# Two-layer block: top-k graph mixing, mixture of experts, attention, quantized feed-forward

A Trainium2 kernel in raw Bass, and a series of changes to it. Each change is traced through the code, then its result is given.

The kernel keeps its working set in SBUF, much of it in views that share the tensor `big`, and each engine runs its own instruction stream ordered by the named semaphores in `S`. The first layer builds a top-k adjacency per batch and sends tokens through a mixture of experts, while the second layer's weight products are prepared per head and per pair in the order of `HEADS_OF` and `PAIRS_OF`. Attention then runs over eight head pairs. In the final feed-forward the scalar engine quantizes each of the eight token tiles, the tensor engine transposes and multiplies them, and the vector engine scales the products and updates `x_sb`. The transposed hidden tile goes from `psb[5]` into one of two slots of `qguT`, and `qb2T_ps`, `qb2T_ok` and `yd_ps` count the transposes, the copies and the down projections.

## The inputs

The reference program's inputs, by name, type and shape:

~~~text
x: float32 [4, 256, 256]
ctx_512: float32 [4, 256, 64]
L0_xattn_Wq: float32 [64, 64]
L0_xattn_Wk: float32 [64, 64]
L0_xattn_gamma_raw: float32 []
L0_ffn_router_w: float32 [256, 8]
L0_ffn_gate_w: float32 [8, 256, 512]
L0_ffn_up_w: float32 [8, 256, 512]
L0_ffn_down_w: float32 [8, 512, 256]
L1_xattn_Wq: float32 [2048, 256]
L1_xattn_w_kc_q: float32 [16, 128, 192]
L1_xattn_w_kc_kv: float32 [16, 128, 64]
L1_xattn_W_qr: float32 [16, 192, 64]
L1_xattn_W_kr: float32 [16, 64, 64]
L1_xattn_Wo: float32 [256, 2048]
L1_ffn_w_gate: float32 [1024, 256]
L1_ffn_w_up: float32 [1024, 256]
L1_ffn_w_down: float32 [256, 1024]
~~~

## The kernel

This version passes the check below. Parts that the changes do not touch are left out, as marked.

~~~python
from contextlib import ExitStack
import concourse.bass as bass
from concourse import mybir
from concourse.alu_op_type import AluOpType as ALU
F32 = mybir.dt.float32
BF16 = mybir.dt.bfloat16
U32 = mybir.dt.uint32
I32 = mybir.dt.int32
ACT = mybir.ActivationFunctionType
AX = mybir.AxisListType.X
P = 128
B, N, D = 4, 256, 256
T = B * N // P
HALVES = N // P
C = D // P
DC = 64
TOPK = max(1, int(N * 0.3))
ROUNDS = -(-TOPK // 8)
E, I = 8, 512
SLOTS = T + E - 1
HEADS, HK, QD, R = 16, 128, 192, 64
PAIRS = HEADS // 2
QH = QD // 2
FI = 1024
MAGIC = 1.5 * 2.0 ** 23
LN_EPS = 1e-5
Q_EPS = 1e-5
LOWEST = -3.0e38
ON_DVE = 3
HEADS_OF = (range(0, 6), range(6, 11), range(11, HEADS), ())
PAIRS_OF = ((), (0, 1, 2), (3, 4, 5, 6), (7,))
def program(nc, x, ctx, w0q, w0k, gamma, router, gate_w, up_w, down_w, w1q, kcq, kckv, wqr, wkr, wo,
            fg, fu, fd, rope_q, rope_k, out, moe_in, moe_out):
    es = ExitStack()
    with es:
        def sb(name, shape, dt=F32):
            return es.enter_context(nc.sbuf_tensor(name, shape, dt))
        def sem(name):
            return es.enter_context(nc.semaphore(name))
        big = sb("big", [P, 3 * 8192])
        gate_sb = big[:, 0:8192].rearrange("p (e c i) -> p e c i", e=E, c=C)
        up_sb = big[:, 8192:16384].rearrange("p (e c i) -> p e c i", e=E, c=C)
        down_sb = big[:, 16384:24576].rearrange("p (e c i) -> p e c i", e=E, c=I // P)
        w1q_sb = big[:, 0:4096].rearrange("p (h m) -> p h m", h=HEADS)
        kcq_sb = big[:, 4096:7168].rearrange("p (h q) -> p h q", h=HEADS)
        wo_sb = big[:, 8192:12288].rearrange("p (c n) -> p c n", c=C)
        kckv_sb = big[:, 12288:13312].rearrange("p (h d) -> p h d", h=HEADS)
        woT_sb = big[:, 13312:14336].rearrange("p (b h m) -> p b h m", b=2, h=2)
        sim = big[:, 16384:18432].rearrange("p (t m) -> p t m", t=T)
        sig = big[:, 18432:20480].rearrange("p (t m) -> p t m", t=T)
        adj = big[:, 20480:22528].rearrange("p (t m) -> p t m", t=T)
        left = big[:, 22528:23040].rearrange("p (b m) -> p b m", b=2)
        asum = big[:, 23040:23552].rearrange("p (b m) -> p b m", b=2)
        ctx_sb = big[:, 23552:24064].rearrange("p (t d) -> p t d", t=T)
        rT = big[:, 24064:24576].rearrange("p (c n) -> p c n", c=C)
        ctxT_all = big[:, 0:8192].rearrange("p (a n) -> p a n", a=PAIRS)
        cosq = big[:, 8192:8960]
        sinq = big[:, 8960:9728]
        m1 = big[:, 16384:17920].rearrange("p (b j n) -> p b j n", b=2, j=3)
        m2 = big[:, 17920:19456].rearrange("p (b j n) -> p b j n", b=2, j=3)
        roped = big[:, 19456:20992].rearrange("p (b j n) -> p b j n", b=2, j=3)
        probsT = big[:, 20992:22016].rearrange("p (k g n) -> p k g n", k=2, g=4)
        qrT = big[:, 22016:22528].rearrange("p (b n) -> p b n", b=2)
        yg = big[:, 0:2048].rearrange("p (t m) -> p t m", t=T)
        kr_all = sb("kr_all", [P, PAIRS, T * P])
        a_all = sb("a_all", [P, PAIRS, C, 2 * QD])
        m_all = sb("m_all", [P, PAIRS, D])
        x_sb = sb("x_sb", [P, T, D])
        ln_sb = sb("ln_sb", [P, T, D])
        lnT = sb("lnT", [P, C, T * P])
        bufA = sb("bufA", [P, T * P])
        bufB = sb("bufB", [P, T * P])
        ctxT = bufA[0:DC, :]
        kvrT = bufB[0:DC, :]
        uT = lnT[0:DC, 0, :]
        wkr_sb = lnT[0:DC, 1, :]
        kvr = sb("kvr", [P, T, DC])
        krope = sb("krope", [P, 2, HALVES, DC])
        ktmp = ln_sb[:, 0:2, :].rearrange("p a m -> p (a m)").rearrange("p (t d) -> p t d", t=T)
        w0q_sb = sb("w0q_sb", [DC, DC])
        w0k_sb = sb("w0k_sb", [DC, DC])
        g_sb = sb("g_sb", [DC, DC])
        router_sb = sb("router_sb", [P, C, E])
        ident = sb("ident", [P, P])
        identb = sb("identb", [P, P], BF16)
        tri = sb("tri", [P, P], BF16)
        ones = sb("ones", [P, P])
        onesb = sb("onesb", [P, P], BF16)
        zero = sb("zero", [P, D])
        m8 = sb("m8", [P, 2, 8])
        spare = sb("spare", [P, 1])
        stats = sb("stats", [P, T, 6])
        mv = sb("mv", [P, T, 2])
        rstd = sb("rstd", [P, T])
        veps = sb("veps", [P, T])
        neghalf = sb("neghalf", [P, T])
        gam = sb("gam", [P, 4])
        route = sb("route", [P, T, E])
        top = sb("top", [P, T])
        first = sb("first", [P, T])
        eq = sb("eq", [P, T, E])
        onehot = sb("onehot", [P, T, E], BF16)
        eminus = sb("eminus", [P, E])
# ... lines 104 to 130 left out
        FCHUNKS = B * (PAIRS - 2)
        FW = 3 * FI * D // P // FCHUNKS
# ... lines 133 to 142 left out
        qgub = big[:, 11264:11776].bitcast(BF16)
        qguT = big[:, 22528:23552].bitcast(BF16).rearrange("p (b n) -> p b n", b=2)
        fsum = sb("fsum", [P, 3])
        fscale = sb("fscale", [P, 3])
# ... lines 147 to 152 left out
        psum = es.enter_context(nc.psum_tensor("psum", [P, 8, 512], F32))
        ps = [psum[:, i, :] for i in range(8)]
        psb = [ps[i].bitcast(BF16) for i in range(8)]
        names = """x_in0 x_in1 ctx_in w0_in gam_in router_in rope_k_in wkr_in w1q_in kcq_in wo_in kckv_in
            gate_in up_in down_in zero_out ident_ok masks_ok kvr_ok  ctxT_ps ctxT_ok g_ps g_ok uT_ps uT_ok
# ... lines 158 to 165 left out
            fw_in0 fw_in1 fw_in2 fsum_ok ftot_ps fscale_ok fround_ok fclip_ok fq_ok fT_ps fT_ok fT_ok2 stat3_ok gu_ok rstd3_ok
            s_ok  qb_ok qbT_ps qbT_ok g2_ps u2_ps silu2_ok s2_ok  qb2_ok qb2T_ps qb2T_ok
            yd_ps x4_ok""".split()
        S = {n: sem(n) for n in names}
        def link(eng, name, count, ins):
            count[0] += 1
            ins.then_inc(S[name], 1)
            eng.wait_ge(S[name], count[0])
        CTXT_BANK, UT_BANK = (0, 1, 3, 4), (2, 0, 1, 3)
        def o_bank(t):
            return t if t < 2 else 7
        def adjT_bank(b):
            return 7 if b == B - 1 else 2
        def past(s, k):
            return s >= k if isinstance(s, int) else True
        def all_pairs(eng, body):
            body(0, 0)
            with eng.Fori(0, (PAIRS - 2) // 2) as g:
                body(g * 2 + 1, 1)
                body(g * 2 + 2, 0)
            body(PAIRS - 1, 1)
# ... lines 187 to 216 left out
            def slot_in(j, s):
                sp.dma_start(xs[:, j, :], moe_in[bass.ds(s * P, P), :]).then_inc(S[f"xs_in{j}"], 16)
            def slot_out(s, n):
                sp.wait_ge(S["ys_ok"], s + 1)
                sp.dma_start(moe_out[bass.ds(s * P, P), :], ys[:, n, :]).then_inc(S[f"ys_out{n}"], 16)
# ... lines 222 to 235 left out
            def pair_weights(p):
                a, b = (wqr[bass.ds(p * 2 + g, 1), :, :].rearrange("a (f q) r -> (a q) f r", f=2) for g in range(2))
                rest = P - QH
                for dst, src in ((wqr_sb[0:QH, 0:2, 0:R], a), (wqr_sb[QH:P, 0:2, R:2 * R], b[0:rest]),
                                 (wqr_sb[0:P // 2, 2, R:2 * R], b[rest:QH, 0]), (wqr_sb[P // 2:P, 2, R:2 * R], b[rest:QH, 1])):
                    sp.dma_start(dst, src).then_inc(S["wqr_in"], 16)
# ... lines 242 to 286 left out
            def inv_std(t, k=1):
                link(pool, "pool_step", n, pool.tensor_scalar(veps[:, t:t + k], mv[:, t:t + k, 1], LN_EPS, None, ALU.add))
                return pool.tensor_tensor(rstd[:, t:t + k], veps[:, t:t + k], neghalf[:, t:t + k], ALU.pow)
            pool.wait_ge(S["gam_ok"], 2)
            def base(b):
                for t in (2 * b, 2 * b + 1):
                    pool.wait_ge(S["stat_ok"], t + 1)
                    link(pool, "pool_step", n, inv_std(t))
                    link(pool, "pool_step", n, pool.tensor_scalar(ln_sb[:, t, :], x_sb[:, t, :], mv[:, t, 0:1],
                                                                  rstd[:, t:t + 1], ALU.subtract, ALU.mult))
                    link(pool, "pool_step", n, pool.tensor_scalar(ln_sb[:, t, :], ln_sb[:, t, :], gam[:, 2:3], None, ALU.mult))
                    pool.tensor_tensor(x_sb[:, t, :], x_sb[:, t, :], ln_sb[:, t, :], ALU.add).then_inc(S["base_ok"], 1)
# ... lines 299 to 330 left out
            def stage_keys(s, p, b):
                if past(s, 2):
                    pool.wait_ge(S["score_ps"], s - 1)
                pool.tensor_copy(krs[:, b % 2, :], kr_all[:, bass.ds(p, 1), b * N:(b + 1) * N].rearrange("p a n -> p (a n)"))\
                    .then_inc(S["krs_ok"], 1)
# ... lines 336 to 351 left out
        def _(act):
            n = [0]
            def context_T(b):
                act.wait_ge(S["ctxT_ps"], b + 1)
                act.copy(ctxT[:, b * N:(b + 1) * N], ps[CTXT_BANK[b]][0:DC, 0:N]).then_inc(S["ctxT_ok"], 1)
# ... lines 357 to 380 left out
            def router(b):
                act.wait_ge(S["lnT_ps"], b + 1)
                act.copy(rT, ps[2].rearrange("p (c n) -> p c n", c=C)).then_inc(S["lnT_ok"], 1)
                act.wait_ge(S["logit_ps"], b + 1)
                act.activation(route[:, 2 * b:2 * b + 2, :], ps[2][:, 0:2 * E].rearrange("p (t e) -> p t e", t=2),
                               ACT.Sigmoid).then_inc(S["route_ok"], 1)
            for b in range(B):
                for h in HEADS_OF[b]:
# ... lines 389 to 393 left out
                    else:
                        rest = P - QH
                        act.copy(tiles[:, :, :, QH:P], w[:, :, :, 0:rest])
                        act.copy(a_all[:, h // 2, :, 2 * P:3 * P].rearrange("p c (f q) -> p c f q", f=2), w[:, :, :, rest:QH])\
                           .then_inc(S["a_ok"], 1)
                for a in PAIRS_OF[b]:
                    for i in range(2):
                        act.wait_ge(S["kr_ps"], 2 * a + i + 1)
# ... lines 402 to 411 left out
            def tokens_T(s, n2, free):
                act.wait_ge(S["xsT_ps"], s + 1)
                if free is not None:
                    act.wait_ge(S["up_ps"], free)
                act.copy(xsT[:, n2, :], ps[4][:, 0:D]).then_inc(S["xsT_ok"], 1)
            def silu(s, n2, ring):
                act.wait_ge(S["gate_ps"], s + 1)
                if ring:
                    act.wait_ge(S["hid_ok"], s - 1)
                act.activation(silu_g[:, n2, :], ps[n2][:, :], ACT.Silu).then_inc(S["silu_ok"], 1)
            def hidden_T(s, n2, ring):
                act.wait_ge(S["hidT_ps"], s + 1)
                if ring:
                    act.wait_ge(S["y_ps"], s - 1)
                act.copy(hidT[:, n2, :], ps[5][:, :]).then_inc(S["hidT_ok"], 1)
            def y_out(s, n2, landed):
                act.wait_ge(S["y_ps"], s + 1)
                if landed is not None:
                    act.wait_ge(S[f"ys_out{n2}"], landed)
                act.copy(ys[:, n2, :], ps[6][:, 0:D]).then_inc(S["ys_ok"], 1)
            act.wait_ge(S["scat_out"], 16 * T)
            def step(s, n2, landed):
                silu(s, n2, past(s, 2))
                if past(s, 1):
                    hidden_T(s - 1, 1 - n2, past(s, 3))
                if not (isinstance(s, int) and s == SLOTS - 1):
                    tokens_T(s + 1, 1 - n2, s if past(s, 1) else None)
                if past(s, 1):
                    y_out(s - 1, 1 - n2, landed)
            tokens_T(0, 0, None)
            for s in range(3):
                step(s, s % 2, None)
            with act.Fori(0, (SLOTS - 5) // 2) as g:
                for j in range(2):
                    step(g * 2 + (3 + j), (1 + j) % 2, g * 16 + 16)
            for s in range(SLOTS - 2, SLOTS):
                step(s, s % 2, 16 * ((s - 1) // 2))
            hidden_T(SLOTS - 1, (SLOTS - 1) % 2, True)
            y_out(SLOTS - 1, (SLOTS - 1) % 2, 16 * ((SLOTS - 1) // 2))
            act.activation(spare[:, :], neghalf[:, 0:1], ACT.Exp)
            for b in range(B):
                act.wait_ge(S["ln2T_ps"], b + 1)
                act.copy(lnT[:, :, b * N:(b + 1) * N], ps[(4, 7)[b % 2]].rearrange("p (c m) -> p c m", c=C)).then_inc(S["ln2T_ok"], 1)
            def small_queries_T(s, n2):
                act.wait_ge(S["qr_ps"], s + 1)
                if past(s, 2):
                    act.wait_ge(S["score_ps"], s - 1)
                act.copy(qrT[:, n2, :], ps[2][:, 0:N]).then_inc(S["qrT_ok"], 1)
            def exponentials(s, n2):
                if past(s, 2):
                    act.wait_ge(S["probT_ps1"], s - 1)
                    act.wait_ge(S["rsum_ok"], s * 2 - 2)
                for g in range(4):
                    if g % 2 == 0:
                        act.wait_ge(S["nmax_ok"], s * 2 + (g // 2 + 1))
                    act.activation(probs[:, n2, g, :], ps[4 + g // 2][:, (g % 2) * N:(g % 2 + 1) * N], ACT.Exp,
                                   bias=nmax[:, n2, g:g + 1], accum_out=psums[:, n2, g:g + 1]).then_inc(S["exp_ok"], 1)
            def pair_context_T(s, p, b):
                act.wait_ge(S["ctxT2_ps"], s + 1)
                act.copy(ctxT_all[:, bass.ds(p, 1), b * N:(b + 1) * N].rearrange("p a n -> p (a n)"),
                         ps[3][:, 0:N]).then_inc(S["ctxT2_ok"], 1)
            small_queries_T(0, 0)
            def body(p, odd):
                for b in range(B):
                    s = p * B + b
                    first, final = (isinstance(p, int) and p == k for k in (0, PAIRS - 1))
                    exponentials(s, b % 2)
                    if past(s, 1):
                        pair_context_T(s - 1, p - (1 if b == 0 else 0), (b - 1) % B)
                    if not (final and b == B - 1):
                        small_queries_T(s + 1, (b + 1) % 2)
                    if not isinstance(p, int):
                        act.wait_ge(S["fscale_ok"], 1)
                        at = bass.ds((s - B) * FW, FW)
                        act.activation(fraw[:, at], fraw[:, at], ACT.Copy, scale=finvs[:, bass.ds(s - B, 1)], bias=MAGIC)\
                           .then_inc(S["fround_ok"], 1)
                    act.wait_ge(S["probT_ps0"], s + 1)
                    if past(s, 1):
                        act.wait_ge(S["ctxT2_ps"], s)
                    act.copy(probsT[:, 0].rearrange("p g n -> p (g n)"), ps[6]).then_inc(S["probT_ok0"], 1)
                    if first and b < 3:
                        act.wait_ge(S[f"fw_in{b}"], 16)
                        if b:
                            act.wait_ge(S["fsum_ok"], b)
                        act.activation(fabs, fraw[:, b * 2048:(b + 1) * 2048], ACT.Abs, accum_out=fsum[:, b:b + 1]).then_inc(S["fsum_ok"], 1)
                    if not isinstance(p, int):
                        act.wait_ge(S["fclip_ok"], s - (B - 1))
                        act.activation(fq[:, at], fraw[:, at], ACT.Copy, bias=-MAGIC).then_inc(S["fq_ok"], 1)
            all_pairs(act, body)
            pair_context_T(PAIRS * B - 1, PAIRS - 1, B - 1)
            for k in range(0, 6, 2):
                act.wait_ge(S["fT_ps"], k + 1)
                act.copy(fT[:, k // 2, (k % 2) * FI:(k % 2 + 1) * FI], psb[2 + k][:, :]).then_inc(S["fT_ok"], 1)
            def quantize(src, f32, b16, scale, ready, t, free, done):
                act.wait_ge(S[ready], t + 1)
                if t:
                    act.wait_ge(S[done], t)
                link(act, "act_step", n, act.activation(f32, src, ACT.Copy, scale=scale, bias=MAGIC))
                if t:
                    act.wait_ge(S[free], t)
                act.activation(b16, f32, ACT.Copy, bias=-MAGIC).then_inc(S[done], 1)
            def silu_gate(t):
                act.wait_ge(S["g2_ps"], t + 1)
                if t >= 2:
                    act.wait_ge(S["gu_ok"], t - 1)
                act.activation(silu2[:, t % 2, :], psum[:, 0:2, :].rearrange("p a n -> p (a n)"), ACT.Silu,
                               scale=outs[:, t, 0:1]).then_inc(S["silu2_ok"], 1)
            for t in range(-2, T + 1):
                if t + 2 < T:
                    quantize(ln_sb[:, t + 2, :], qtok, qtokb, qinv[:, 0, t + 2:t + 3], "s_ok", t + 2, "qbT_ps", "qb_ok")
                if 1 <= t <= T - ON_DVE:
                    act.wait_ge(S["qb2T_ps"], t)
                    if t >= 3:
                        act.wait_ge(S["yd_ps"], t - 2)
                    act.copy(qguT[:, (t - 1) % 2, :], psb[5][:, :]).then_inc(S["qb2T_ok"], 1)
                if t + 2 < T:
                    act.wait_ge(S["qbT_ps"], t + 3)
                    if t >= 0:
                        act.wait_ge(S["u2_ps"], t + 1)
                    act.copy(qtokT[:, t % 2, :], psb[4][:, 0:D]).then_inc(S["qbT_ok"], 1)
                if 0 <= t + 1 < T:
                    silu_gate(t + 1)
                if 0 <= t < T:
                    quantize(gu[:, t % 2, :], qgu, qgub, qinv[:, 1, t:t + 1], "s2_ok", t, "qb2T_ps", "qb2_ok")
        @block.vector
        def _(dve):
            n = [0]
            def moments(t, done):
                link(dve, "dve_step", n, dve.bn_stats(stats[:, t, :], x_sb[:, t, :]))
                dve.bn_aggr(mv[:, t, :], stats[:, t, :]).then_inc(S[done], 1)
            for t in range(T):
                if t % 4 == 0:
                    dve.wait_ge(S[f"x_in{t // 4}"], 16)
                moments(t, "stat_ok")
            def top_k(b):
                dve.wait_ge(S["sim_ok"], 2 * b + 2)
                if b:
                    dve.wait_ge(S["adj_ok"], 2 * b)
                at = [None, None]
                for r in range(ROUNDS):
                    for i in range(2):
                        if at[i]:
                            dve.wait_ge(S["dve_step"], at[i])
                        src = sim[:, 2 * b + i, :] if r == 0 else left[:, i, :]
                        dve.max(out=m8[:, i, :], in_=src).then_inc(S["dve_step"], 1)
                        n[0] += 1
                        at[i] = n[0]
                    if r < ROUNDS - 1:
                        for i in range(2):
                            dve.wait_ge(S["dve_step"], at[i])
                            src = sim[:, 2 * b + i, :] if r == 0 else left[:, i, :]
                            dve.match_replace(out=left[:, i, :], in_to_replace=m8[:, i, :], in_values=src,
                                              imm_value=LOWEST).then_inc(S["dve_step"], 1)
                            n[0] += 1
                            at[i] = n[0]
                    if b and r == 5:
                        new_x(b - 1)
                    if b and r == 8:
                        normalize(b - 1)
                dve.wait_ge(S["sig_ok"], b + 1)
                for i in range(2):
                    dve.wait_ge(S["dve_step"], at[i])
                    t = 2 * b + i
                    kth = (TOPK - 1) % 8
                    dve.scalar_tensor_tensor(out=adj[:, t, :], in0=sim[:, t, :], scalar=m8[:, i, kth:kth + 1],
                                             in1=sig[:, t, :], op0=ALU.is_ge, op1=ALU.mult).then_inc(S["adj_ok"], 1)
            def new_x(b):
                dve.wait_ge(S["adjT_ps"], b + 1)
                dve.wait_ge(S["base_ok"], 2 * b + 2)
                dve.wait_ge(S["gam_ok"], 2)
                dve.wait_ge(S["adj_ok"], 2 * b + 2)
                for i in range(2):
                    t = 2 * b + i
                    link(dve, "dve_step", n, dve.tensor_tensor(asum[:, i, :], ps[adjT_bank(b)][:, i * N:(i + 1) * N], adj[:, t, :], ALU.add))
                for i in range(2):
                    t = 2 * b + i
                    dve.scalar_tensor_tensor(out=x_sb[:, t, :], in0=asum[:, i, :], scalar=gam[:, 3:4],
                                             in1=x_sb[:, t, :], op0=ALU.mult, op1=ALU.add).then_inc(S["x1_ok"], 1)
                for i in range(2):
                    t = 2 * b + i
                    dve.wait_ge(S["x1_ok"], t + 1)
                    moments(t, "stat1_ok")
            def normalize(b):
                dve.wait_ge(S["rstd_ok"], b + 1)
                for t in (2 * b, 2 * b + 1):
                    dve.tensor_scalar(ln_sb[:, t, :], x_sb[:, t, :], mv[:, t, 0:1], rstd[:, t:t + 1],
                                      ALU.subtract, ALU.mult).then_inc(S["ln_ok"], 1)
# ... lines 599 to 604 left out
            def te(a):
                return a.unsqueeze(2).to_broadcast([P, T, E])
            def over_t(a):
                return a.unsqueeze(1).to_broadcast([P, T, E])
# ... lines 609 to 633 left out
            def hidden(s, n2, ring):
                dve.wait_ge(S["silu_ok"], s + 1)
                dve.wait_ge(S["up_ps"], s + 1)
                if ring:
                    dve.wait_ge(S["hidT_ps"], s - 1)
                dve.tensor_tensor(hid[:, n2, :], ps[2 + n2][:, :], silu_g[:, n2, :], ALU.mult).then_inc(S["hid_ok"], 1)
# ... lines 640 to 657 left out
            def normalize_batch(b):
                dve.wait_ge(S["rstd2_ok"], b + 1)
                for t in (2 * b, 2 * b + 1):
                    ins = dve.tensor_scalar(ln_sb[:, t, :], x_sb[:, t, :], mv[:, t, 0:1], rstd[:, t:t + 1], ALU.subtract, ALU.mult)
                ins.then_inc(S["ln2_ok"], 1)
            def rope_products(s, n2):
                dve.wait_ge(S["qbig_ps0"], s + 1)
                if past(s, 2):
                    dve.wait_ge(S["roped_ok"], s - 1)
                for dst, tab in ((m1, cosq), (m2, sinq)):
                    ins = dve.tensor_tensor(dst[:, n2, 0:2].rearrange("p j n -> p (j n)"), ps[0], tab[:, 0:2 * N], ALU.mult)
                ins.then_inc(S["rope_mul0"], 1)
            def rope_products_rest(s, n2):
                dve.wait_ge(S["qbig_ps1"], s + 1)
                dve.tensor_tensor(m1[:, n2, 2, :], ps[1][:, 0:N], cosq[:, 2 * N:3 * N], ALU.mult)
                up, dn = slice(0, P // 2), slice(P // 2, P)
                for i, o in ((up, dn), (dn, up)):
                    ins = dve.tensor_tensor(m2[o, n2, 2, :], ps[1][i, 0:N], sinq[i, 2 * N:3 * N], ALU.mult)
                ins.then_inc(S["rope_mul1"], 1)
            def stage_query_weights(p, odd):
                if past(p, 2):
                    dve.wait_ge(S["qbig_ps1"], p * B - B)
                for c in range(C):
                    ins = dve.tensor_copy(a_st[odd][c], a_all[:, bass.ds(p, 1), c, :].rearrange("p a n -> p (a n)"))
                ins.then_inc(S["astage_ok"], 1)
# ... lines 683 to 703 left out
                        dve.wait_ge(S["exp_ok"], s * 4 - 4)
                    for g in range(2):
                        dve.tensor_reduce(nmax[:, n2, 2 * g:2 * g + 2], ps[4 + g].rearrange("p (t n) -> p t n", t=2),
                                          AX, ALU.max, negate=True).then_inc(S["nmax_ok"], 1)
                    if not (last and b >= B - 2):
                        rope_products(s + 2, n2)
                    if b == 0 and not last:
                        stage_query_weights(p + 1, 1 - odd)
                    for i in range(2):
                        h = slice(2 * i, 2 * i + 2)
                        dve.wait_ge(S["exp_ok"], s * 4 + (2 * i + 2))
                        dve.reciprocal(rsum[:, n2, h], psums[:, n2, h]).then_inc(S["rsum_ok"], 1)
                        dve.wait_ge(S["rsum_ok"], s * 2 + (i + 1))
                        dve.tensor_tensor(probs[:, n2, h, :], probs[:, n2, h, :],
                                          rsum[:, n2, h].unsqueeze(2).to_broadcast([P, 2, N]), ALU.mult).then_inc(S["probs_ok"], 1)
                    if not (last and b >= B - 2):
                        rope_products_rest(s + 2, n2)
                    if isinstance(p, int) and p == 0 and b == B - 1:
                        dve.wait_ge(S["ftot_ps"], 1)
                        link(dve, "dve_step", n, dve.tensor_scalar(fscale[:, :], ps[3][:, N:N + 3], 1.0 / (FI * D), Q_EPS, ALU.mult, ALU.add))
                        link(dve, "dve_step", n, dve.reciprocal(finv[:, :], fscale[:, :]))
                        dve.tensor_copy(finvs[:, :].rearrange("p (w c) -> p w c", w=3),
                                        finv[:, :].unsqueeze(2).to_broadcast([P, 3, FCHUNKS // 3])).then_inc(S["fscale_ok"], 1)
                    if not isinstance(p, int):
                        dve.wait_ge(S["fround_ok"], s - (B - 1))
                        at = bass.ds((s - B) * FW, FW)
                        dve.tensor_scalar(fraw[:, at], fraw[:, at], MAGIC + 1.0, MAGIC - 1.0, ALU.min, ALU.max).then_inc(S["fclip_ok"], 1)
                    dve.wait_ge(S["probT_ps1"], s + 1)
                    if past(s, 1):
                        dve.wait_ge(S["ctxT2_ps"], s)
                    dve.tensor_copy(probsT[:, 1].rearrange("p g n -> p (g n)"), ps[7]).then_inc(S["probT_ok1"], 1)
            all_pairs(dve, body)
            def add_attention(t):
                dve.wait_ge(S["o_ps"], t + 1)
                dve.tensor_tensor(x_sb[:, t, :], x_sb[:, t, :], ps[o_bank(t)][:, 0:D], ALU.add).then_inc(S["x3_ok"], 1)
                dve.wait_ge(S["x3_ok"], t + 1)
                moments(t, "stat3_ok")
            def row_scale(k, t):
                link(dve, "dve_step", n, dve.tensor_scalar(qs[:, k, t:t + 1], amax[:, k, t:t + 1], 1.0 / 127.0, Q_EPS, ALU.mult, ALU.add))
                dve.reciprocal(qinv[:, k, t:t + 1], qs[:, k, t:t + 1])
                w = slice(0, 2) if k == 0 else slice(2, 3)
                return dve.tensor_scalar(outs[:, t, w], fscale[:, w], qs[:, k, t:t + 1], None, ALU.mult)
            def scale_tokens(t):
                dve.wait_ge(S["rstd3_ok"], t + 1)
                link(dve, "dve_step", n, dve.tensor_scalar(ln_sb[:, t, :], x_sb[:, t, :], mv[:, t, 0:1], rstd[:, t:t + 1],
                                                           ALU.subtract, ALU.mult))
                link(dve, "dve_step", n, dve.tensor_reduce(amax[:, 0, t:t + 1], ln_sb[:, t, :], AX, ALU.max, apply_absolute_value=True))
                row_scale(0, t).then_inc(S["s_ok"], 1)
            def hidden(t):
                dve.wait_ge(S["silu2_ok"], t + 1)
                dve.wait_ge(S["u2_ps"], t + 1)
                dve.scalar_tensor_tensor(
                    out=gu[:, t % 2, :], in0=psum[:, 2:4, :].rearrange("p a n -> p (a n)"), scalar=outs[:, t, 1:2],
                    in1=silu2[:, t % 2, :], op0=ALU.mult, op1=ALU.mult).then_inc(S["gu_ok"], 1)
                dve.wait_ge(S["gu_ok"], t + 1)
                link(dve, "dve_step", n, dve.tensor_reduce(amax[:, 1, t:t + 1], gu[:, t % 2, :], AX, ALU.max, apply_absolute_value=True))
                row_scale(1, t).then_inc(S["s2_ok"], 1)
            def last_x(t):
                dve.wait_ge(S["yd_ps"], t + 1)
                dve.scalar_tensor_tensor(out=x_sb[:, t, :], in0=ps[6][:, 0:D], scalar=outs[:, t, 2:3],
                                         in1=x_sb[:, t, :], op0=ALU.mult, op1=ALU.add).then_inc(S["x4_ok"], 1)
            add_attention(0)
            add_attention(1)
            scale_tokens(0)
            for k in range(1, 6, 2):
                dve.wait_ge(S["fT_ps"], k + 1)
                dve.tensor_copy(fT[:, k // 2, (k % 2) * FI:(k % 2 + 1) * FI], psb[2 + k][:, :]).then_inc(S["fT_ok2"], 1)
            for t in range(-1, T + 2):
                if t + 2 < T:
                    scale_tokens(t + 2)
                if 0 <= t < T:
                    hidden(t)
                if T - ON_DVE < t <= T:
                    dve.wait_ge(S["qb2T_ps"], t)
                    dve.wait_ge(S["yd_ps"], t - 2)
                    dve.tensor_copy(qguT[:, (t - 1) % 2, :], psb[5][:, :]).then_inc(S["qb2T_ok"], 1)
                if t >= 2:
                    last_x(t - 2)
                if t + 3 < T:
                    add_attention(t + 3)
        @block.tensor
        def _(pe):
            pe.wait_ge(S["w0_in"], 32)
            pe.matmul(ps[2][0:DC, 0:DC], w0q_sb[:, :], w0k_sb[:, :], start=True, stop=True).then_inc(S["g_ps"], 1)
            pe.wait_ge(S["ident_ok"], 2)
            pe.wait_ge(S["ctx_in"], 16)
            for b in range(B):
                for i in range(HALVES):
                    mm = pe.transpose(ps[CTXT_BANK[b]][0:DC, i * P:(i + 1) * P], ctx_sb[:, 2 * b + i, :], ident[:, :])
                mm.then_inc(S["ctxT_ps"], 1)
            pe.wait_ge(S["g_ok"], 1)
            for b in range(B):
                pe.wait_ge(S["ctxT_ok"], b + 1)
                pe.matmul(ps[UT_BANK[b]][0:DC, 0:N], g_sb[:, :], ctxT[:, b * N:(b + 1) * N], start=True, stop=True)\
                  .then_inc(S["uT_ps"], 1)
                pe.wait_ge(S["uT_ok"], b + 1)
                for t in (2 * b, 2 * b + 1):
                    if t >= 3:
                        pe.wait_ge(S["sim_ok"], t - 2)
                    pe.matmul(ps[5 + t % 3][:, 0:N], uT[:, t * P:(t + 1) * P], ctxT[:, b * N:(b + 1) * N],
                              start=True, stop=True).then_inc(S["sim_ps"], 1)
            pe.wait_ge(S["kvr_ok"], B)
            for t in range(T):
                mm = pe.transpose(ps[t // 4][0:DC, (t % 4) * P:(t % 4 + 1) * P], kvr[:, t, :], ident[:, :])
            mm.then_inc(S["kvrT_ps"], 1)
            pe.wait_ge(S["kvrT_ok"], 2)
            pe.wait_ge(S["w1q_in"], 16)
            pe.wait_ge(S["kcq_in"], 16)
            def query_weights(h):
                if h >= 2:
                    pe.wait_ge(S["a_ok"], h - 1)
                for c in range(C):
                    mm = pe.matmul(ps[h % 2][:, c * QD:(c + 1) * QD], w1q_sb[:, h, c * P:(c + 1) * P], kcq_sb[:, h, :],
                                   start=True, stop=True)
                mm.then_inc(S["a_ps"], 1)
            def keys(a):
                for i in range(2):
                    if a:
                        pe.wait_ge(S["kr_ok"], 2 * a - 1 + i)
                    pe.matmul(ps[3 + i][:, :], wkr_sb[:, a * P:(a + 1) * P], kvrT[:, 512 * i:512 * i + 512],
                              start=True, stop=True).then_inc(S["kr_ps"], 1)
            def out_weights_T(a):
                if a >= 2:
                    pe.wait_ge(S["woT_ok"], a - 1)
                for g in range(2):
                    for c in range(C):
                        at = g * D + c * P
                        mm = pe.transpose(ps[5 + a % 2][:, at:at + P], wo_sb[:, c, (2 * a + g) * HK:(2 * a + g + 1) * HK], ident[:, :])
                mm.then_inc(S["woT_ps"], 1)
            def out_weights(a):
                pe.wait_ge(S["woT_ok"], a + 1)
                if a:
                    pe.wait_ge(S["m_ok"], a)
                for g in range(2):
                    mm = pe.matmul(ps[7][g * DC:(g + 1) * DC, 0:D], kckv_sb[:, 2 * a + g, :], woT_sb[:, a % 2, g, :],
                                   start=True, stop=True)
                mm.then_inc(S["m_ps"], 1)
            def router(b):
                if b == 0:
                    pe.wait_ge(S["router_in"], 16)
                pe.wait_ge(S["ln_ok"], 2 * b + 2)
                if b:
                    pe.wait_ge(S["route_ok"], b)
                for c in range(C):
                    for i in range(HALVES):
                        at = c * N + i * P
                        mm = pe.transpose(ps[2][:, at:at + P], ln_sb[:, 2 * b + i, c * P:(c + 1) * P], ident[:, :])
                mm.then_inc(S["lnT_ps"], 1)
# ... lines 852 to 870 left out
            for b in range(B):
                for h in HEADS_OF[b]:
                    query_weights(h)
                for a in PAIRS_OF[b]:
                    keys(a)
                    if a == 0:
# ... lines 877 to 901 left out
            def expert_of(s):
                at = slot_e[0:1, s:s + 1] if isinstance(s, int) else slot_e[0:1, bass.ds(s, 1)]
                return pe.value_load(at, min_val=0, max_val=E - 1)
            def tokens_in(s, j, landed, ring):
                pe.wait_ge(S[f"xs_in{j}"], landed)
                if ring:
                    pe.wait_ge(S["xsT_ok"], s)
                for c in range(C):
                    mm = pe.transpose(ps[4][:, c * P:(c + 1) * P], xs[:, j, c * P:(c + 1) * P], ident[:, :])
                mm.then_inc(S["xsT_ps"], 1)
            def project(s, n2, e, w, bank, done):
                for c in range(C):
                    mm = pe.matmul(ps[bank][:, :], xsT[:, n2, c * P:(c + 1) * P],
                                   w[:, bass.ds(e, 1), c, :].rearrange("p a i -> p (a i)"),
                                   start=(c == 0), stop=(c == C - 1))
                mm.then_inc(S[done], 1)
            def gate(s, n2, e, ring):
                pe.wait_ge(S["xsT_ok"], s + 1)
                if ring:
                    pe.wait_ge(S["silu_ok"], s - 1)
                project(s, n2, e, gate_sb, n2, "gate_ps")
            def up(s, n2, e, ring):
                if ring:
                    pe.wait_ge(S["hid_ok"], s - 1)
                project(s, n2, e, up_sb, 2 + n2, "up_ps")
            def hidden_T(s, n2, ring):
                pe.wait_ge(S["hid_ok"], s + 1)
                if ring:
                    pe.wait_ge(S["hidT_ok"], s)
                for c in range(I // P):
                    mm = pe.transpose(ps[5][:, c * P:(c + 1) * P], hid[:, n2, c * P:(c + 1) * P], ident[:, :])
                mm.then_inc(S["hidT_ps"], 1)
# ... lines 934 to 1072 left out
            for w in range(3):
                for k in range(2):
                    if (w, k) == (0, 1):
                        pe.wait_ge(S["ctxT2_ok"], PAIRS * B)
                    for j in range(8):
# ... lines 1078 to 1081 left out
                        at += w * FI * D // P
                        mm = pe.transpose(psb[2 + 2 * w + k][:, j * P:(j + 1) * P], fq[:, at:at + P], identb[:, :])
                    mm.then_inc(S["fT_ps"], 1)
            def hidden_T2(t):
                pe.wait_ge(S["qb2_ok"], t + 1)
                if t:
                    pe.wait_ge(S["qb2T_ok"], t)
                for c in range(FI // P):
                    mm = pe.transpose(psb[5][:, c * P:(c + 1) * P], qgub[:, c * P:(c + 1) * P], identb[:, :])
                mm.then_inc(S["qb2T_ps"], 1)
            def tokens_T2(t):
                pe.wait_ge(S["qb_ok"], t + 1)
                if t:
                    pe.wait_ge(S["qbT_ok"], t)
                for c in range(C):
                    mm = pe.transpose(psb[4][:, c * P:(c + 1) * P], qtokb[:, c * P:(c + 1) * P], identb[:, :])
                mm.then_inc(S["qbT_ps"], 1)
            def gate_up(t):
                pe.wait_ge(S["qbT_ok"], t + 1)
                for w, bank, done, free in ((wgT, 0, "g2_ps", "silu2_ok"), (wuT, 2, "u2_ps", "gu_ok")):
                    if t:
                        pe.wait_ge(S[free], t)
                    for i in range(2):
                        for c in range(C):
                            mm = pe.matmul(ps[bank + i][:, :], qtokT[:, t % 2, c * P:(c + 1) * P], w[:, c, i * 512:(i + 1) * 512],
                                           start=(c == 0), stop=(c == C - 1))
                    mm.then_inc(S[done], 1)
            def down2(t):
                pe.wait_ge(S["qb2T_ok"], t + 1)
                if t:
                    pe.wait_ge(S["x4_ok"], t)
                for c in range(FI // P):
                    mm = pe.matmul(ps[6][:, 0:D], qguT[:, t % 2, c * P:(c + 1) * P], wdT[:, c, :],
                                   start=(c == 0), stop=(c == FI // P - 1))
                mm.then_inc(S["yd_ps"], 1)
            for t in range(-1, T + 1):
                if t + 3 < T:
# ... lines 1119 to 1132 left out
def _rope(length, dim):
    import numpy as np
    inv = (1.0 / np.power(np.float32(10000.0), np.arange(0, dim, 2, dtype=np.float32) / np.float32(dim))).astype(np.float32)
    f = np.arange(length, dtype=np.float32)[:, None] * inv[None, :]
    sin, cos = np.repeat(np.sin(f), 2, axis=-1), np.repeat(np.cos(f), 2, axis=-1)
    sin[:, :dim // 2] *= -1
    return cos, sin
def _rope_queries():
    import numpy as np
    cos, sin = _rope(N, QD)
    sin = np.roll(sin, QH, axis=-1)
    low = np.concatenate([np.arange(QH), np.arange(QH)])
    dims = np.stack([low[:P], low[:P] + QH, np.concatenate([low[P:], low[P:] + QH])])
    return np.ascontiguousarray(np.stack([t.T[dims].transpose(1, 0, 2).reshape(P, 3 * N) for t in (cos, sin)]), np.float32)
_INS = ['x', 'ctx_512', 'L0_xattn_Wq', 'L0_xattn_Wk', 'L0_xattn_gamma_raw', 'L0_ffn_router_w', 'L0_ffn_gate_w',
        'L0_ffn_up_w', 'L0_ffn_down_w', 'L1_xattn_Wq', 'L1_xattn_w_kc_q', 'L1_xattn_w_kc_kv', 'L1_xattn_W_qr',
        'L1_xattn_W_kr', 'L1_xattn_Wo', 'L1_ffn_w_gate', 'L1_ffn_w_up', 'L1_ffn_w_down']
def kernel(**inputs):
# ... lines 1151 to 1156 left out
    for name in _INS:
# ... lines 1158 to 1161 left out
        args.append(nc.dram_tensor(f"in_{name}_dram", a.shape, _mybir.dt.from_np(a.dtype), kind="ExternalInput").ap())
    for name, a in (("rope_q", _rope_queries()), ("rope_k", _np.stack(_rope(N, DC)))):
        arrays[f"in_{name}_dram"] = a
        args.append(nc.dram_tensor(f"in_{name}_dram", a.shape, _mybir.dt.float32, kind="ExternalInput").ap())
    args.append(nc.dram_tensor("out_0_dram", (B, N, D), _mybir.dt.float32, kind="ExternalOutput").ap())
    for name in ("moe_in", "moe_out"):
        args.append(nc.dram_tensor(name, (SLOTS * P, D), _mybir.dt.float32, kind="Internal").ap())
# ... lines 1169 to 1172 left out
~~~

## The check

Each version is built for the chip and then run in the instruction-level simulator with its race detector on. The run must end, and the outputs must be finite and agree with the reference within bounds. A version can fail by a data race (a PSUM bank conflict among them), a semaphore race, a deadlock, NaN or inf, wrong values, a read of memory that it has not written, or a refusal by the build. The simulator fills memory that was never written with NaN and refuses most reads of bytes that still belong to an earlier tile.

## Change 1, to the kernel above

~~~diff
--- before.py
+++ after.py
@@ -26,9 +26,8 @@
 LN_EPS = 1e-5
 Q_EPS = 1e-5
 LOWEST = -3.0e38
-ON_DVE = 3
 HEADS_OF = (range(0, 6), range(6, 11), range(11, HEADS), ())
-PAIRS_OF = ((), (0, 1, 2), (3, 4, 5, 6), (7,))
+PAIRS_OF = ((), (0, 1, 2), (3, 4, 5), (6, 7))
 def program(nc, x, ctx, w0q, w0k, gamma, router, gate_w, up_w, down_w, w1q, kcq, kckv, wqr, wkr, wo,
             fg, fu, fd, rope_q, rope_k, out, moe_in, moe_out):
     es = ExitStack()
@@ -519,7 +518,7 @@
             for t in range(-2, T + 1):
                 if t + 2 < T:
                     quantize(ln_sb[:, t + 2, :], qtok, qtokb, qinv[:, 0, t + 2:t + 3], "s_ok", t + 2, "qbT_ps", "qb_ok")
-                if 1 <= t <= T - ON_DVE:
+                if t >= 1:
                     act.wait_ge(S["qb2T_ps"], t)
                     if t >= 3:
                         act.wait_ge(S["yd_ps"], t - 2)
@@ -773,10 +772,6 @@
                     scale_tokens(t + 2)
                 if 0 <= t < T:
                     hidden(t)
-                if T - ON_DVE < t <= T:
-                    dve.wait_ge(S["qb2T_ps"], t)
-                    dve.wait_ge(S["yd_ps"], t - 2)
-                    dve.tensor_copy(qguT[:, (t - 1) % 2, :], psb[5][:, :]).then_inc(S["qb2T_ok"], 1)
                 if t >= 2:
                     last_x(t - 2)
                 if t + 3 < T:
~~~

The change drops `ON_DVE` and the vector engine's copies into `qguT`, gives the scalar engine every copy with `t >= 1`, and moves pair 6 to the last batch in `PAIRS_OF`. Two things are to be checked: whether `qb2T_ok` reaches every count that `hidden_T2` and `down2` wait for, and whether the engines that walk `PAIRS_OF` keep a matching order for pair 6's buffers and banks.

The scalar engine's loop takes `t` from -2 to 8, since `T` is 8, so `if t >= 1:` issues copies for `t` = 1 to 8: eight increments of `qb2T_ok`. `hidden_T2` waits for counts 1 to 7 and `down2` for 1 to 8. The copy at `t` waits for `qb2T_ps` at `t`, and from `t` = 3 for `yd_ps` at `t - 2`. That count comes from `down2(t - 3)`, the last reader of slot `(t - 1) % 2`, which needs copy `t - 2` and, from `t` = 4, `last_x(t - 4)`, both of earlier steps. Every count up to 8 therefore arrives.

The tensor and scalar engines index the same `PAIRS_OF[b]`, and its tuples, joined, read 0 to 7 with pair 6 now in batch 3. The waits count by `a`: `keys(6)` waits for `kr_ok` at 11 and 12 and raises `kr_ps` to 13 and 14, the counts the scalar engine awaits for pair 6. `out_weights(7)` waits for `m_ok` at 7, so pair 6 has left bank 7 first. Pair 6 keeps its order on both engines.

Verdict: it passes the check.

Result: the version passed the check.

## Change 2, on top of change 1

~~~diff
--- before.py
+++ after.py
@@ -503,8 +503,6 @@
                 act.copy(fT[:, k // 2, (k % 2) * FI:(k % 2 + 1) * FI], psb[2 + k][:, :]).then_inc(S["fT_ok"], 1)
             def quantize(src, f32, b16, scale, ready, t, free, done):
                 act.wait_ge(S[ready], t + 1)
-                if t:
-                    act.wait_ge(S[done], t)
                 link(act, "act_step", n, act.activation(f32, src, ACT.Copy, scale=scale, bias=MAGIC))
                 if t:
                     act.wait_ge(S[free], t)
~~~

The change removes from `quantize` the wait on `S[done]` that preceded the activation writing `f32`. Two things are to be checked: whether the previous read of `qtok` is ordered before its next write by the wait on `qbT_ps`, and whether the previous read of `qgu` is ordered before its next write, for every `t`, by the scalar engine's wait on `qb2T_ps`.

`quantize` for token tile `u` runs in the scalar engine's iteration `u - 2` and writes `qtok`. One iteration earlier, before the copy into `qtokT`, the same engine executed `act.wait_ge(S["qbT_ps"], t + 3)` with `t` = `u - 3`, a wait for count `u`. `tokens_T2(u - 1)` raises that count after waiting for `qb_ok` at `u`, the increment on the activation that read `qtok` for tile `u - 1`. The Trainium skill's page on PSUM states that an increment attached to an engine instruction fires at its completion. The old read is finished before the new write, for `u` = 1 to 7.

`qgu` is written in iterations `t` = 0 to 7. For `t` = 1 to 7 the copy branch, under `if t >= 1:`, comes before that write in the iteration and waits for `qb2T_ps` at `t`. `hidden_T2(t - 1)` raises it after waiting for `qb2_ok` at `t`, which the read of `qgu` for tile `t - 1` increments. Tile 0 has no earlier read. Every write of `qgu` therefore follows the read before it.

Verdict: it passes the check.

Result: the version passed the check.

## Change 3, to the kernel above

~~~diff
--- before.py
+++ after.py
@@ -26,7 +26,7 @@
 LN_EPS = 1e-5
 Q_EPS = 1e-5
 LOWEST = -3.0e38
-ON_DVE = 3
+ON_DVE = 0
 HEADS_OF = (range(0, 6), range(6, 11), range(11, HEADS), ())
 PAIRS_OF = ((), (0, 1, 2), (3, 4, 5, 6), (7,))
 def program(nc, x, ctx, w0q, w0k, gamma, router, gate_w, up_w, down_w, w1q, kcq, kckv, wqr, wkr, wo,
@@ -504,8 +504,6 @@
                 act.copy(fT[:, k // 2, (k % 2) * FI:(k % 2 + 1) * FI], psb[2 + k][:, :]).then_inc(S["fT_ok"], 1)
             def quantize(src, f32, b16, scale, ready, t, free, done):
                 act.wait_ge(S[ready], t + 1)
-                if t:
-                    act.wait_ge(S[done], t)
                 link(act, "act_step", n, act.activation(f32, src, ACT.Copy, scale=scale, bias=MAGIC))
                 if t:
                     act.wait_ge(S[free], t)
~~~

The change sets `ON_DVE` to 0 and removes from `quantize` the wait on `S[done]` that preceded the activation writing `f32`. Two things are to be checked: whether another wait on the scalar engine orders each read of `qgu` and `qtok` before the next write, and whether the two `ON_DVE` conditions together cover each copy into `qguT` exactly once.

With `ON_DVE` at 0 the scalar engine's branch `if 1 <= t <= T - ON_DVE:` is taken for `t` = 1 to 8, and it stands ahead of the `quantize` of `gu` in the iteration. Its `act.wait_ge(S["qb2T_ps"], t)` needs `hidden_T2(t - 1)`, which waits for `qb2_ok` at `t`, the increment of the activation that read `qgu` for tile `t - 1`. Tiles 1 to 7 of `qgu` are thus written after the previous read has completed. For `qtok`, tile `u` is written in iteration `u - 2`; iteration `u - 3` waited for `qbT_ps` at `u`, raised by `tokens_T2(u - 1)` behind `qb_ok` at `u`, the increment of the previous read. Both buffers stay ordered.

The vector engine's condition `if T - ON_DVE < t <= T:` becomes 8 < `t` <= 8 and selects nothing. The scalar engine's eight copies raise `qb2T_ok` from 0 to 8, and `down2(7)` waits for 8. Each tile reaches slot `(t - 1) % 2` of `qguT` once, behind `yd_ps` at `t - 2` from `t` = 3.

Verdict: it passes the check.

Result: the version passed the check.

## Change 4, on top of change 1

~~~diff
--- before.py
+++ after.py
@@ -26,8 +26,9 @@
 LN_EPS = 1e-5
 Q_EPS = 1e-5
 LOWEST = -3.0e38
+ON_DVE = 1
 HEADS_OF = (range(0, 6), range(6, 11), range(11, HEADS), ())
-PAIRS_OF = ((), (0, 1, 2), (3, 4, 5), (6, 7))
+PAIRS_OF = ((), (0, 1, 2), (3, 4, 5, 6), (7,))
 def program(nc, x, ctx, w0q, w0k, gamma, router, gate_w, up_w, down_w, w1q, kcq, kckv, wqr, wkr, wo,
             fg, fu, fd, rope_q, rope_k, out, moe_in, moe_out):
     es = ExitStack()
@@ -518,7 +519,7 @@
             for t in range(-2, T + 1):
                 if t + 2 < T:
                     quantize(ln_sb[:, t + 2, :], qtok, qtokb, qinv[:, 0, t + 2:t + 3], "s_ok", t + 2, "qbT_ps", "qb_ok")
-                if t >= 1:
+                if 1 <= t <= T - ON_DVE:
                     act.wait_ge(S["qb2T_ps"], t)
                     if t >= 3:
                         act.wait_ge(S["yd_ps"], t - 2)
~~~

The change defines `ON_DVE = 1`, bounds the scalar engine's copy into `qguT` by `1 <= t <= T - ON_DVE`, and returns pair 6 to the third batch in `PAIRS_OF`. Two things are to be checked: whether the engines that walk `PAIRS_OF` agree on the order of pair 6, and whether some engine issues every increment of `qb2T_ok` that `down2` waits for.

The tensor and scalar engines both index `PAIRS_OF[b]`, whose tuples in sequence still read 0 to 7. Batch 2 now ends with pair 6: `keys(6)` raises `kr_ps` to 13 and 14, and the scalar engine awaits 13 and 14 in that same batch. Pair 7 follows in batch 3 with 15 and 16, so the engines agree there.

`T - ON_DVE` is 7, so the scalar engine copies into `qguT` for `t` = 1 to 7 and `qb2T_ok` ends at 7; iteration `t` = 8 fails the condition. The version it starts from had taken the vector engine's copies out, so that loop goes from `hidden(t)` to `last_x(t - 2)`. `hidden_T2(7)` waits for 7, passes, and leaves the last hidden tile in `psb[5]`.

`down2(7)` then waits for `qb2T_ok` at 8 and finds 7. `yd_ps` stays at 7 while `last_x(7)` waits for 8, and `x4_ok` stays at 7. The vector engine waits on the tensor engine, which waits for a copy the scalar engine's finished loop did not issue: a deadlock.

Verdict: it deadlocks.

Result: the version deadlocked.

~~~text
DeadlockException: Deadlock detected!
simulate(): machine quiescent with 6 timeline(s) still parked — deadlock:
  The program has branches, so an instruction said to be still to come may never run.
  Core 0: PE is stuck at I-5511 (EventSemaphore, just before kernel.py:1110): qb2T_ok (Sem239) is 7 and must be >= 8. Everything found on this core that adds to it has run; ACT I-1787 (TensorCopy, kernel.py:526) is the last in program order.
  Core 0: DVE is stuck at I-3236 (TensorScalarPtr, kernel.py:763): yd_ps (Sem240) is 7 and must be >= 8. PE I-5519 (Matmult, kernel.py:1110) would add 1, but comes 8 instructions after I-5511, where PE is stuck.
[cut]
~~~

## Change 5, on top of change 1

~~~diff
--- before.py
+++ after.py
@@ -26,8 +26,9 @@
 LN_EPS = 1e-5
 Q_EPS = 1e-5
 LOWEST = -3.0e38
+ON_DVE = 0
 HEADS_OF = (range(0, 6), range(6, 11), range(11, HEADS), ())
-PAIRS_OF = ((), (0, 1, 2), (3, 4, 5), (6, 7))
+PAIRS_OF = ((), (0, 1, 2), (3, 4, 5, 6), (7,))
 def program(nc, x, ctx, w0q, w0k, gamma, router, gate_w, up_w, down_w, w1q, kcq, kckv, wqr, wkr, wo,
             fg, fu, fd, rope_q, rope_k, out, moe_in, moe_out):
     es = ExitStack()
@@ -518,7 +519,7 @@
             for t in range(-2, T + 1):
                 if t + 2 < T:
                     quantize(ln_sb[:, t + 2, :], qtok, qtokb, qinv[:, 0, t + 2:t + 3], "s_ok", t + 2, "qbT_ps", "qb_ok")
-                if t >= 1:
+                if 1 <= t <= T - ON_DVE:
                     act.wait_ge(S["qb2T_ps"], t)
                     if t >= 3:
                         act.wait_ge(S["yd_ps"], t - 2)
~~~

The change defines `ON_DVE = 0`, bounds the scalar engine's copy into `qguT` by `1 <= t <= T - ON_DVE`, and returns pair 6 to the third batch in `PAIRS_OF`. Two things are to be checked: whether some engine issues every increment of `qb2T_ok` that `down2` waits for, and whether the engines that walk `PAIRS_OF` agree on the order of pair 6.

`T - ON_DVE` is 8 and the scalar engine's loop runs to `t` = 8, so the bounded condition takes `t` = 1 to 8 and raises `qb2T_ok` eight times. `down2(7)` waits for 8, the largest count asked. In iteration 8 the copy is the only branch taken. It waits for `qb2T_ps` at 8, raised by `hidden_T2(7)`, which needs `qb2_ok` at 8 from iteration 7's `quantize` and `qb2T_ok` at 7 from that iteration's copy. It also waits for `yd_ps` at 6, raised by `down2(5)`, the previous reader of slot 1, which needs copy 6 and `last_x(4)`. Each need was issued in an earlier step, so every increment arrives.

Batch 2 of `PAIRS_OF` now holds 3, 4, 5, 6 and batch 3 holds 7; the tensor and scalar engines index this same tuple. `keys(6)` waits for `kr_ok` at 11 and 12 and raises `kr_ps` to 13 and 14, which the scalar engine awaits in batch 2. `keys(7)` waits for 13 and 14 and follows in batch 3. Pair 6 has one position on both engines.

Verdict: it passes the check.

Result: the version passed the check.

## Change 6, on top of change 5

~~~diff
--- before.py
+++ after.py
@@ -26,7 +26,7 @@
 LN_EPS = 1e-5
 Q_EPS = 1e-5
 LOWEST = -3.0e38
-ON_DVE = 0
+ON_DVE = 3
 HEADS_OF = (range(0, 6), range(6, 11), range(11, HEADS), ())
 PAIRS_OF = ((), (0, 1, 2), (3, 4, 5, 6), (7,))
 def program(nc, x, ctx, w0q, w0k, gamma, router, gate_w, up_w, down_w, w1q, kcq, kckv, wqr, wkr, wo,
~~~

The change sets `ON_DVE` to 3, which moves the upper bound of the scalar engine's copies from `psb[5]` into `qguT` to `T - 3`. Two things are to be checked: whether some engine issues every increment of `qb2T_ok` that `hidden_T2` and `down2` wait for, and whether each slot of `qguT` holds the tile that `down2` reads.

The scalar engine's condition is now 1 <= `t` <= 5, so its copies raise `qb2T_ok` to 5. In the version it starts from the vector engine's loop holds no copy into `qguT`: it goes from `hidden(t)` to `last_x(t - 2)`. `hidden_T2(5)` asks for 5 and passes, raising `qb2T_ps` to 6. `down2(5)` asks for 6, and so does `hidden_T2(6)`; the count stays at 5.

The tensor engine can pass neither, so `yd_ps` gets no further than 5. The vector engine gets no further than `last_x(5)`, which waits for `yd_ps` at 6, so `x4_ok` stays at 5. The scalar engine gets no further than `quantize` for hidden tile 7, which waits for `qb2T_ps` at 7, a count that needs `hidden_T2(6)`. Its remaining iteration, `t` = 8, lies outside the bound and adds nothing to `qb2T_ok`, so the three engines stay parked.

As for the slots, `down2(5)` reads slot 1, last filled at `t` = 4 with tile 3. That stale tile would be a second fault, but the wait stands ahead of the matmuls, so the deadlock is met first.

Verdict: it deadlocks.

Result: the version deadlocked.

~~~text
DeadlockException: Deadlock detected!
simulate(): machine quiescent with 9 timeline(s) still parked — deadlock:
  The program has branches, so an instruction said to be still to come may never run.
  Core 0: PE is stuck at I-5465 (EventSemaphore, just before kernel.py:1110): qb2T_ok (Sem239) is 5 and must be >= 6. Everything found on this core that adds to it has run; ACT I-1760 (TensorCopy, kernel.py:526) is the last in program order.
  Core 0: SP is stuck at I-239 (DMACopy, kernel.py:253): x4_ok (Sem241) is 5 and must be >= 6. DVE I-3226 (TensorScalarPtr, kernel.py:763) would add 1, but DVE is stuck at it; 2 more instructions would add to it.
[cut]
~~~
